# A change to a kernel

A Trainium2 kernel in raw Bass for eight cores. Each change is traced through the code before it is run; then its result is given, and at the end why.

## The inputs

From the reference program:

~~~python
kernel_name = 'mk_macaron_d1_jaxref_1024_852b52'
def setup_inputs(seed: int = 0):
    np.random.seed(seed)
    _w = jnp.asarray
    def _L0_attn_setup():
        import jax, jax.numpy as jnp
        import numpy as np
        N_HEAD = 16
        LATENT = 32
        def _rotate_half(x):
            xe = x[..., ::2]
            xo = x[..., 1::2]
            return jnp.stack((-xo, xe), axis=-1).reshape(x.shape)
        def _rope_tables(T, latent_dim, dtype):
            inv_freq = 1.0 / 10000.0 ** (jnp.arange(0, latent_dim, 2, dtype=jnp.float32) / latent_dim)
            t = jnp.arange(T, dtype=jnp.float32)
            freqs = jnp.outer(t, inv_freq)
            cos = jnp.repeat(jnp.cos(freqs), 2, axis=-1)[:, :latent_dim]
            sin = jnp.repeat(jnp.sin(freqs), 2, axis=-1)[:, :latent_dim]
            return (cos.astype(dtype), sin.astype(dtype))
        key = jax.random.key(seed)
        ks = jax.random.split(key, 14)
        C = 1024
        hd = C // N_HEAD
        L = LATENT
        s = 0.02
        return {'x': jax.random.normal(ks[0], (4, 2048, C), jnp.float32), 'c_attn_w': jax.random.normal(ks[1], (3 * C, C), jnp.float32) * s, 'c_attn_b': jnp.zeros((3 * C,), jnp.float32), 'q2l_w': jax.random.normal(ks[2], (L, hd), jnp.float32) * s, 'q2l_b': jnp.zeros((L,), jnp.float32), 'kv2l_w': jax.random.normal(ks[3], (L, hd), jnp.float32) * s, 'kv2l_b': jnp.zeros((L,), jnp.float32), 'l2o_w': jax.random.normal(ks[4], (hd, L), jnp.float32) * s, 'l2o_b': jnp.zeros((hd,), jnp.float32), 'wqk_w': jax.random.normal(ks[5], (L, L), jnp.float32) * s, 'wqk_b': jnp.zeros((L,), jnp.float32), 'cproj_w': jax.random.normal(ks[6], (C, C), jnp.float32) * s, 'cproj_b': jnp.zeros((C,), jnp.float32)}
    _L0_attn_in = _L0_attn_setup()
    def _L0_ffn_setup():
        import jax, jax.numpy as jnp
        import numpy as np
        R = 64
        key = jax.random.key(seed)
        k1, k2, k3 = jax.random.split(key, 3)
        B, S, D_IN, D_OUT = (8, 4096, 1024, 1024)
        x = jax.random.normal(k1, (B, S, D_IN), dtype=jnp.float32)
        weight = jax.random.normal(k2, (D_OUT, D_IN), dtype=jnp.float32) * (1.0 / np.sqrt(D_IN))
        disha = jax.random.normal(k3, (R, D_OUT), dtype=jnp.float32) * 0.01
        return {'x': x, 'weight': weight, 'disha': disha}
    _L0_ffn_in = _L0_ffn_setup()
    _d = {
        "L0_attn_x": _L0_attn_in["x"],
        "L0_attn_c_attn_w": _L0_attn_in["c_attn_w"],
        "L0_attn_c_attn_b": _L0_attn_in["c_attn_b"],
        "L0_attn_q2l_w": _L0_attn_in["q2l_w"],
        "L0_attn_q2l_b": _L0_attn_in["q2l_b"],
        "L0_attn_kv2l_w": _L0_attn_in["kv2l_w"],
        "L0_attn_kv2l_b": _L0_attn_in["kv2l_b"],
        "L0_attn_l2o_w": _L0_attn_in["l2o_w"],
        "L0_attn_l2o_b": _L0_attn_in["l2o_b"],
        "L0_attn_wqk_w": _L0_attn_in["wqk_w"],
        "L0_attn_wqk_b": _L0_attn_in["wqk_b"],
        "L0_attn_cproj_w": _L0_attn_in["cproj_w"],
        "L0_attn_cproj_b": _L0_attn_in["cproj_b"],
        "L0_ffn_weight": _L0_ffn_in["weight"],
        "L0_ffn_disha": _L0_ffn_in["disha"],
    }
    _x0 = _d["L0_attn_x"]
    _d["L0_attn_x"] = jax.random.normal(jax.random.fold_in(jax.random.key(seed), 1), (32, 2048, 1024), dtype=_x0.dtype)
    del _x0
    return _d
~~~

## The kernel

This version passes the check below. Parts that the changes do not touch are left out, as marked.

~~~python
import math
import numpy as np
import ml_dtypes
import contextlib
import concourse.bass as bass
import concourse.mybir as mybir
from concourse.bass_utils import run_bass_kernel_spmd
F32 = mybir.dt.float32
BF16 = mybir.dt.bfloat16
AF = mybir.ActivationFunctionType
ALU = mybir.AluOpType
AX = mybir.AxisListType
BF = ml_dtypes.bfloat16
N_CORES = 8
D = 1024
LAT = 32
T = 512
NXA = 6
NXC = 6
NX = NXA + NXC
NKV = 5
ISQL = 1.0 / math.sqrt(LAT)
EPS = 1e-5
class Counts:
    def __init__(self, known=None):
        self.known = known
        self.total = {}
        self.marks = {}
        self.seen = {}
        self.sems = {}
    def up(self, sem, key, by=1):
        self.total[sem] = self.total.get(sem, 0) + by
        self.marks[sem, key] = self.total[sem]
        return self.sems[sem], by
    def at(self, sem, key):
        return 1 if self.known is None else self.known.marks[sem, key]
    def wait_ge(self, eng, who, sem, key):
        v = self.at(sem, key)
        if self.known is not None and self.seen.get((who, sem), 0) < v:
            self.seen[who, sem] = v
            eng.wait_ge(self.sems[sem], v)
def _host_consts(seq):
    a = np.arange(0, LAT, 2, dtype=np.float32) / np.float32(LAT)
    inv = (np.float32(1.0) / (np.float32(10000.0) ** a)).astype(np.float32)
    t = np.arange(seq, dtype=np.float32)
    freqs = np.outer(t, inv).astype(np.float32)
    cos = np.repeat(np.cos(freqs), 2, axis=1)[:, :LAT]
    sin = np.repeat(np.sin(freqs), 2, axis=1)[:, :LAT]
    sgn = np.where(np.arange(LAT) % 2 == 0, 1.0, -1.0).astype(np.float32)
    cos4 = np.ascontiguousarray(np.tile(cos.T, (4, 1)))
    sin4 = np.ascontiguousarray(np.tile((sin * sgn[None, :]).T, (4, 1)))
    causal = (np.arange(128)[:, None] <= np.arange(128)[None, :]).astype(np.float32)
    ident = np.eye(128, dtype=np.float32)
    swap = ident[np.arange(128) ^ 1]
    headsum = np.zeros((128, 32), np.float32)
    for r in range(4):
        headsum[32 * r:32 * r + 32, r] = 1.0
    pick = np.zeros((128, 128), np.float32)
    pick[0] = 1.0
    pick[32] = 1.0
    consts = np.concatenate([causal, ident, swap, np.ones((128, 128), np.float32), pick, headsum], axis=1)
    return dict(cos4=cos4.astype(BF), sin4=sin4.astype(BF), consts=consts.astype(BF))
SEMS = (["pe_done", "dve_done", "act_done", "pool_done", "const_in", "small_in", "disha_in",
         "cpb_in", "rope_in", "xt_in"]
        + ["me_in%d" % i for i in range(8)]
        + ["xin%d" % i for i in range(NX)] + ["out%d" % i for i in range(NX)])
def build_program(bpc, seq):
    counted = Counts()
    _lay_down(bpc, seq, counted)
    final = Counts(counted)
    return _lay_down(bpc, seq, final)
def _ahead(n):
    o = [("st1", 0), ("st1", 1), ("F1", 0, 0), ("F1", 0, 1), ("st2", 0), ("F1", 1, 0), ("F1", 1, 1),
         ("ap2", 0), ("st1", 2), ("st2", 1), ("F1", 2, 0), ("T2", 0), ("F1", 2, 1), ("ap2", 1), ("st1", 3),
         ("st2", 2), ("F1", 3, 0), ("T2", 1), ("F1", 3, 1), ("ap2", 2), ("st2", 3)]
    if n == 0:
        o += [("T2", 2), ("ap2", 3), ("T2", 3)]
        for m in range(8):
            o += [("fold", m), ("QK", m)] + ([("R", m - 1)] if m > 0 else [])
            o += [("NQ",)] if m == 5 else []
        o += [("fold", 8), ("R", 7), ("fold", 9), ("NK",), ("fold", 10), ("MB",), ("fold", 11)]
        o += [("V", j) for j in range(4)] + [("fold", f) for f in range(12, 16)] + [("ceff",)]
    else:
        o += [("V", 0), ("T2", 2), ("ap2", 3), ("V", 1), ("T2", 3)]
        o += [("QK", 0), ("QK", 1), ("R", 0), ("QK", 2), ("R", 1), ("QK", 3), ("R", 2), ("QK", 4), ("R", 3),
              ("QK", 5), ("R", 4), ("NQ",), ("QK", 6), ("R", 5), ("QK", 7), ("R", 6), ("V", 2), ("R", 7), ("V", 3),
              ("NK",), ("MB",)]
    return [(k[0], n) + k[1:] for k in o]
def _behind(n):
    o = [("CP", 0, 0), ("CP", 0, 1), ("st3", 0), ("CP", 1, 0), ("CP", 1, 1), ("ap3", 0), ("st3", 1),
         ("CP", 2, 0), ("T3", 0), ("CP", 2, 1), ("ap3", 1), ("st3", 2), ("F2", 0, 0), ("T3", 1), ("F2", 0, 1),
         ("CP", 3, 0), ("CP", 3, 1), ("ap3", 2), ("st3", 3), ("F2", 1, 0), ("T3", 2), ("F2", 1, 1), ("ap3", 3),
         ("F2", 2, 0), ("T3", 3), ("F2", 2, 1), ("F2", 3, 0), ("F2", 3, 1)]
    return [(k[0], n) + k[1:] for k in o]
COST = {"F1": 8, "QK": 8, "V": 8, "F2": 8, "CP": 5, "R": 3, "T2": 4, "T3": 4, "NQ": 1, "NK": 1}
PARTS = {"F1": 4, "QK": 4, "V": 4, "F2": 4, "CP": 2}
def _split(o):
    out = []
    for k in o:
        n = PARTS.get(k[0], 1)
        out += [("part", k, p, n) for p in range(n - 1)] + [k]
    return out
def _share(k):
    u = k[1] if k[0] == "part" else k
    return COST.get(u[0], 0) / PARTS.get(u[0], 1)
def _cost(o):
    return sum(_share(k) for k in o)
def _weave(a, c):
    ta, tc = max(sum(COST.get(k[0], 0) for k in a), 1), max(sum(COST.get(k[0], 0) for k in c), 1)
    o, da, dc = [], 0, 0
    a, c = list(a), list(c)
    while a or c:
        if a and (not c or da / ta <= dc / tc):
            k = a.pop(0)
            da += COST.get(k[0], 0)
        else:
            k = c.pop(0)
            dc += COST.get(k[0], 0)
        o.append(k)
    return o
def _behind_of(s, nt, ns):
    if s == ns:
        return [ns - 1]
    if nt < 3:
        return [s - 1] if s >= 1 else []
    t = s % nt
    late = [] if t == 0 else [s - 2, s - 1] if t == nt - 1 else [s - 2]
    return [n for n in late if n >= 0]
def _plan(s, bpc, seq):
    nt = seq // T
    ns = bpc * nt
    behind = [k for n in (_behind_of(s, nt, ns) if s >= 0 else []) for k in _behind(n)]
    fill = _split(_weave(_ahead(s + 1) if s + 1 < ns else [], behind))
    if not 0 <= s < ns:
        return fill
    t = s % nt
    n = 4 * t + 4
    wide = [0.85 + 1.71 * (1 - max(0, c - 4 * t) / 4) for c in range(n)] * 4
    total, span = _cost(fill), sum(wide)
    o = [("S", s, 0)]
    done, i, past = 0, 0, 0
    def take(upto, most):
        nonlocal done, i
        first = done
        while i < len(fill) and done - first < most and done + _share(fill[i]) / 2 <= upto:
            done += _share(fill[i])
            o.append(fill[i])
            i += 1
    take(6, 6)
    for c in range(4 * n):
        past += wide[c] / (0.98 if behind else 0.94)
        if c + 1 < 4 * n:
            o.append(("S", s, c + 1))
        if c % n >= 4 * t or c % n == 0:
            take(total * past / span, 4)
        o.append(("PV", s, c))
        if c % n == n - 1:
            o.append(("end", s, c // n))
        if c + 1 < 4 * n:
            take(total * past / span, 999)
        if c % n == 0 and c > 0:
            o.append(("ymul", s, c // n - 1))
    o += fill[i:]
    o.append(("ymul", s, 3))
    return o
def _lay_down(bpc, seq, K):
    NT = seq // T
    NS = bpc * NT
    NSUB = 4 * NS
    nc = bass.Bass("TRN2", target_bir_lowering=False)
    def dram(name, shape, dt=F32, kind="ExternalInput"):
        return nc.dram_tensor(name, shape, dt, kind=kind).ap()
    d_x = dram("x", [bpc, seq, D])
    d_xT = dram("xT", [bpc, D, seq])
    d_out = dram("out", [bpc, seq, D], kind="ExternalOutput")
    d_wattn = dram("w_attn", [3 * D, D])
    d_cpT = dram("cprojT", [D, D])
    d_cpb = dram("cproj_b", [1, D])
    d_ffnT = dram("ffnT", [D, D])
    d_disha2 = dram("disha2", [128, D])
    NSM = 256 + 192 + 256 + 48 + 8
    d_smalls = dram("smalls", [128, NSM])
    d_bias3 = dram("bias3", [128, 3])
    d_cos4 = dram("cos4", [128, seq], BF16)
    d_sin4 = dram("sin4", [128, seq], BF16)
    d_consts = dram("consts", [128, 672], BF16)
    st = contextlib.ExitStack()
    def sb(name, shape, dt):
        return st.enter_context(nc.sbuf_tensor(name, shape, dt))
    x1_d = dram("x1_d", [NSUB, 128, D], kind="Internal")
    me_w = sb("me_w", [128, 8 * 1024], BF16)
    wqk_w = sb("wqk_w", [128, 8 * 1024], BF16)
    wv_w = sb("wv_w", [128, 8 * 512], BF16)
    cp_w = sb("cp_w", [128, 4 * 1024], BF16)
    c_eff = sb("c_eff", [64, 1024], BF16)
    x_sb = sb("x_sb", [128, NX * 1024], F32)
    xT_sb = sb("xT_sb", [128, 8 * T], BF16)
    ln_sb = sb("ln_sb", [128, 2 * 1024], BF16)
    lnT2 = sb("lnT2", [128, 8 * T], BF16)
    lnT3 = sb("lnT3", [128, 2 * 1024], BF16)
    u_sb = sb("u_sb", [128, 2 * T], BF16)
    w_sb = sb("w_sb", [128, 2 * T], BF16)
    sq_sb = sb("sq_sb", [128, 4 * T], BF16)
    q_sb = sb("q_sb", [128, 2 * 4 * T], BF16)
    k_sb = sb("k_sb", [128, NKV * 4 * T], BF16)
    v_sb = sb("v_sb", [128, NKV * 4 * T], BF16)
    PT = sb("PT", [128, 2 * 4 * T], BF16)
# ... lines 208 to 232 left out
    PS = st.enter_context(nc.psum_tensor("PS", [128, 4096], F32))
    PSB = PS.bitcast(BF16)
    causal, ident, swap = consts[:, 0:128], consts[:, 128:256], consts[:, 256:384]
    ones, pick, headsum = consts[:, 384:512], consts[:, 512:640], consts[:, 640:672]
    ROPE = ((smalls[:, 0:128], smalls[:, 128:256]), (ident, swap))
# ... lines 238 to 251 left out
    def bank(i, hi=512):
        return PS[:, 512 * i:512 * i + hi]
    def xa(i, lo=0, hi=1024):
        s = i % NXA
        return x_sb[:, 1024 * s + lo:1024 * s + hi]
    def xc(i, lo=0, hi=1024):
        s = NXA + i % NXC
        return x_sb[:, 1024 * s + lo:1024 * s + hi]
    for s in SEMS:
        K.sems[s] = st.enter_context(nc.semaphore(s))
    plan = [k for s in range(-1, NS + 1) for k in _plan(s, bpc, seq)]
    CHUNKS = [(k[1], k[2]) for k in plan if k[0] == "PV"]
    chunk_no = {k: i for i, k in enumerate(CHUNKS)}
    APPLY = [k for k in plan if k[0] in ("ap2", "ap3")]
    apply_no = {k: i for i, k in enumerate(APPLY)}
    def nchunk(n):
        return 4 * (n % NT) + 4
    step_of = {k: s for s in range(-1, NS + 1) for k in _plan(s, bpc, seq)}
    def copier(what, n):
        s = step_of[what, n, 0]
        return ("act", "act_done") if s < 0 or s >= NS or s % NT < 2 else ("dve", "dve_done")
    def emptied(k):
        if k[0] in ("T2", "T3"):
            return copier(k[0], k[1])[1], ("ev",) + k
        return "act_done" if k[0] == "R" else "dve_done", ("ev",) + k
    UNITS = [k for k in plan if k[0] in ("F1", "T2", "CP", "T3", "QK", "R", "NQ", "NK", "MB", "V", "F2")]
    unit_no = {k: i for i, k in enumerate(UNITS)}
    def dense(k):
        return 6 + unit_no[k] % 2
    SLAB = [4 + k % 8 for k in range(24)] + [6 + k % 6 for k in range(8)]
    def slab_use(k):
        for b in range(k - 1, -1, -1):
            if SLAB[b] == SLAB[k]:
                return b
        return None
    def caster(k):
        return ("dve", "dve_done") if k % 2 == 0 else ("act", "act_done")
    def sync_prog(sy):
        def part(i):
            n, j = divmod(i, 4)
            b, t = divmod(n, NT)
            return b, slice(T * t + 128 * j, T * t + 128 * j + 128)
        def load_x(i):
            b, rows = part(i)
            sy.dma_start(out=xa(i), in_=d_x[b, rows, :]).then_inc(*K.up("xin%d" % (i % NXA), i, 16))
        def load_rope(n):
            t = n % NT
            for dst, src in ((cos_sb, d_cos4), (sin_sb, d_sin4)):
                sy.dma_start(out=dst[:], in_=src[:, T * t:T * t + T]).then_inc(*K.up("rope_in", n, 16))
        def slab(k):
            before = slab_use(k)
            if before is not None:
                K.wait_ge(sy, "sync", caster(before)[1], ("cast", before))
            else:
                K.wait_ge(sy, "sync", "dve_done", ("me", min(7, SLAB[k] - 3)))
            src = d_wattn[128 * k:128 * k + 128, :] if k < 24 else d_cpT[128 * (k - 24):128 * (k - 24) + 128, :]
            sy.dma_start(out=x_sb[:, 1024 * SLAB[k]:1024 * SLAB[k] + 1024], in_=src).then_inc(
                *K.up("xin%d" % SLAB[k], ("slab", k), 16))
# ... lines 310 to 331 left out
        def keep_x1(i):
            K.wait_ge(sy, "sync", "dve_done", ("ev", "F1", i // 4, i % 4, 1))
            sy.dma_start(out=x1_d[i], in_=xa(i)).then_inc(*K.up("out%d" % (i % NXA), i, 16))
        def next_x(i):
            if i + NXA < NSUB:
                K.wait_ge(sy, "sync", "out%d" % (i % NXA), i)
                K.wait_ge(sy, "sync", "dve_done", ("ap2", i // 4, i % 4))
                load_x(i + NXA)
        def load_x1(i):
            s = NXA + i % NXC
            if i >= NXC:
                K.wait_ge(sy, "sync", "out%d" % s, i - NXC)
            else:
                K.wait_ge(sy, "sync", caster(last[s])[1], ("cast", last[s]))
            K.wait_ge(sy, "sync", "out%d" % (i % NXA), i)
            sy.dma_start(out=xc(i), in_=x1_d[i]).then_inc(*K.up("xin%d" % s, i, 16))
        def store(i):
            b, rows = part(i)
            K.wait_ge(sy, "sync", "dve_done", ("ev", "F2", i // 4, i % 4, 1))
            sy.dma_start(out=d_out[b, rows, :], in_=xc(i)).then_inc(*K.up("out%d" % (NXA + i % NXC), i, 16))
        for k in plan:
            if k[0] == "F1" and k[3] == 1:
                keep_x1(4 * k[1] + k[2])
            elif k[0] == "ap2":
                i = 4 * k[1] + k[2]
                next_x(i)
                if i < NXC:
                    load_x1(i)
            elif k[0] == "F2" and k[3] == 1:
                i = 4 * k[1] + k[2]
                if 0 < i and i - 1 + NXC < NSUB:
                    load_x1(i - 1 + NXC)
                store(i)
            elif k[0] == "QK" and k[2] == 7 and k[1] + 1 < NS:
                K.wait_ge(sy, "sync", "dve_done", ("ev", "QK", k[1], 7))
                load_rope(k[1] + 1)
        for j in range(min(NXC, NSUB)):
            K.marks["out%d" % (NXA + j), "last"] = K.total["out%d" % (NXA + j)]
            K.wait_ge(sy, "sync", "out%d" % (NXA + j), "last")
    def pool_prog(pool):
        pool.memset(mhalf[:], -0.5).then_inc(*K.up("pool_done", "const"))
        pool.memset(phalf[:], 0.5).then_inc(*K.up("pool_done", "const"))
        def load_xT(n):
            b, t = divmod(n, NT)
            if n > 0:
                K.wait_ge(pool, "pool", "pe_done", ("F1", n - 1, 3, 1))
            for h in range(2):
                pool.dma_start(out=xT3[:, 4 * h:4 * h + 4, :],
                               in_=d_xT[b, 512 * h:512 * h + 512, T * t:T * t + T].rearrange(
                                   "(d p) t -> p d t", p=128)).then_inc(*K.up("xt_in", n, 16))
        def rstd(what, n, j):
            i = 4 * (int(what[2]) - 1) + j
            f = 4.0 if what == "st1" else 1.0
            K.wait_ge(pool, "pool", "dve_done", (what, n, j))
            pool.tensor_scalar(vv[:, i:i + 1], mv[:, 2 * i + 1:2 * i + 2], f, f * EPS, ALU.mult,
                               ALU.add).then_inc(*K.up("pool_done", ("vv", what, n, j)))
            K.wait_ge(pool, "pool", "pool_done", ("vv", what, n, j))
            pool.tensor_tensor(rs[:, i:i + 1], vv[:, i:i + 1], mhalf[:], ALU.pow).then_inc(
                *K.up("pool_done", ("rs", what, n, j)))
        def square(n, m):
            K.wait_ge(pool, "pool", "act_done", ("ev", "R", n, m))
            if m >= 4:
                K.wait_ge(pool, "pool", "pe_done", ("NQ", n))
            elif n > 0:
                K.wait_ge(pool, "pool", "pe_done", ("NK", n - 1))
            src = qk_dst(n, m)
            pool.tensor_tensor(sq_sb[:, T * (m % 4):T * (m % 4) + T], src, src, ALU.mult).then_inc(
                *K.up("pool_done", ("sq", n, m)))
        def bound(n):
            K.wait_ge(pool, "pool", "dve_done", ("ev", "MB", n))
            pool.tensor_tensor(mroot[:], mx[:], phalf[:], ALU.pow).then_inc(*K.up("pool_done", ("mroot", n)))
            K.wait_ge(pool, "pool", "pool_done", ("mroot", n))
            if n >= 2:
                K.wait_ge(pool, "pool", "act_done", ("exp", n - 2, 4 * nchunk(n - 2) - 1))
            pool.tensor_scalar(bexp[:, 4 * (n % 2):4 * (n % 2) + 4], mroot[:], -1.0, None,
                               ALU.mult).then_inc(*K.up("pool_done", ("bexp", n)))
        load_xT(0)
        for k in plan:
            if k[0] in ("st1", "st2", "st3"):
                rstd(*k)
            elif k[0] == "R":
                square(*k[1:])
            elif k[0] == "MB":
                bound(k[1])
            elif k[0] == "F1" and k[2:] == (3, 1) and k[1] + 1 < NS:
                load_xT(k[1] + 1)
    def qk_dst(n, m):
        if m < 4:
            return q_sb[:, 2048 * (n % 2) + T * m:2048 * (n % 2) + T * m + T]
        return k_sb[:, 2048 * (n % NKV) + T * (m - 4):2048 * (n % NKV) + T * (m - 4) + T]
    def pe_prog(pe):
        def share(k, p, n):
            return range(8 * p // n, 8 * (p + 1) // n), start_unit(k) if p == 0 else dense(k)
        def start_unit(k):
            u = unit_no[k]
            if u >= 2:
                K.wait_ge(pe, "pe", *emptied(UNITS[u - 2]))
            return dense(k)
        def f1(n, j, h, p=3, of=4):
            ds, bk = share(("F1", n, j, h), p, of)
            K.wait_ge(pe, "pe", "xt_in", n)
            for d in ds:
                if n == 0:
                    K.wait_ge(pe, "pe", "dve_done", ("me", d))
                mm = pe.matmul(bank(bk), xT3[:, d, 128 * j:128 * j + 128],
                               me_w[:, 1024 * d + 512 * h:1024 * d + 512 * h + 512],
                               start=(d == 0), stop=(d == 7))
            if p == of - 1:
                mm.then_inc(*K.up("pe_done", ("F1", n, j, h)))
        def turn(what, n, j):
            bk = start_unit((what, n, j))
            ap = ("ap" + what[1], n, j)
            p = apply_no[ap] % 2
            K.wait_ge(pe, "pe", "dve_done", ap)
            for d in range(8):
                mm = pe.transpose(PSB4[:, bk, d, :], ln_sb[:, 1024 * p + 128 * d:1024 * p + 128 * d + 128], ident)
            mm.then_inc(*K.up("pe_done", (what, n, j)))
        def qk(n, m, p=3, of=4):
            ds, bk = share(("QK", n, m), p, of)
            for j in range(4):
                K.wait_ge(pe, "pe", *emptied(("T2", n, j)))
            if n == 0:
                K.wait_ge(pe, "pe", "act_done", ("fold", 2 * m))
                K.wait_ge(pe, "pe", "dve_done", ("fold", 2 * m + 1))
            for d in ds:
                mm = pe.matmul(bank(bk), wqk_w[:, 1024 * d + 128 * m:1024 * d + 128 * m + 128],
                               lnT2_3[:, d, :], start=(d == 0), stop=(d == 7))
            if p == of - 1:
                mm.then_inc(*K.up("pe_done", ("QK", n, m)))
        def rope(n, m):
            bk = start_unit(("R", n, m))
            K.wait_ge(pe, "pe", "dve_done", ("ev", "QK", n, m))
            for i, src in enumerate((u_sb, w_sb)):
                mm = pe.matmul(bank(bk), ROPE[m // 4][i], src[:, T * (m % 2):T * (m % 2) + T],
                               start=(i == 0), stop=(i == 1))
            mm.then_inc(*K.up("pe_done", ("R", n, m)))
        def norms(what, n):
            bk = start_unit((what, n))
            K.wait_ge(pe, "pe", "pool_done", ("sq", n, 3 if what == "NQ" else 7))
            for g in range(4):
                mm = pe.matmul(PS[32 * g:32 * g + 32, 512 * bk:512 * bk + 512], headsum,
                               sq_sb[:, T * g:T * g + T], start=True, stop=True, tile_position=(0, 32 * g))
            mm.then_inc(*K.up("pe_done", (what, n)))
        def spread(n):
            bk = start_unit(("MB", n))
            K.wait_ge(pe, "pe", "dve_done", ("diag", n))
            pe.matmul(bank(bk, 128), ones, diag[:], start=True, stop=True).then_inc(*K.up("pe_done", ("MB", n)))
        def value(n, j, p=3, of=4):
            ds, bk = share(("V", n, j), p, of)
            K.wait_ge(pe, "pe", *emptied(("T2", n, j)))
            if n == 0:
                K.wait_ge(pe, "pe", "act_done", ("fold", 22))
                K.wait_ge(pe, "pe", "dve_done", ("fold", 23))
            for d in ds:
                mm = pe.matmul(bank(bk), lnT2_3[:, d, 128 * j:128 * j + 128], wv_w[:, 512 * d:512 * d + 512],
                               start=(d == 0), stop=(d == 7))
            if p == of - 1:
                mm.then_inc(*K.up("pe_done", ("V", n, j)))
        def project(n, j, h, p=1, of=2):
            gs, bk = ((0, 1) if p == 0 else (2, 3)), start_unit(("CP", n, j, h)) if p == 0 else dense(("CP", n, j, h))
            K.wait_ge(pe, "pe", "dve_done", ("y", n, 3))
            if p == 0:
                pe.matmul(bank(bk), pick[0:64, :], c_eff[:, 512 * h:512 * h + 512], start=True, stop=False)
            for g in gs:
                mm = pe.matmul(bank(bk), y4[:, n % 3, g, 128 * j:128 * j + 128],
                               cp_w[:, 1024 * g + 512 * h:1024 * g + 512 * h + 512], start=False, stop=(g == 3))
            if p == of - 1:
                mm.then_inc(*K.up("pe_done", ("CP", n, j, h)))
        def f2(n, j, h, p=3, of=4):
            ds, bk = share(("F2", n, j, h), p, of)
            K.wait_ge(pe, "pe", *emptied(("T3", n, j)))
            for d in ds:
                mm = pe.matmul(bank(bk), lnT3_4[:, j % 2, d, :],
                               me_w[:, 1024 * d + 512 * h:1024 * d + 512 * h + 512],
                               start=(d == 0), stop=(d == 7))
            if p == of - 1:
                mm.then_inc(*K.up("pe_done", ("F2", n, j, h)))
        def scores(n, i):
            t = n % NT
            g, c = divmod(i, nchunk(n))
            off = max(0, 128 * (c - 4 * t))
            kt = (n - t + c // 4) % NKV
            e = chunk_no[n, i]
            if i == 0:
                K.wait_ge(pe, "pe", "act_done", ("ev", "R", n, 7))
            if e > 0:
                K.wait_ge(pe, "pe", "act_done", ("exp",) + CHUNKS[e - 1])
            for r in range(4):
                mm = pe.matmul(PS[:, 512 * r + off:512 * r + 512],
                               k_sb[32 * r:32 * r + 32, 2048 * kt + T * g + 128 * (c % 4):
                                    2048 * kt + T * g + 128 * (c % 4) + 128],
                               q_sb[32 * r:32 * r + 32, 2048 * (n % 2) + T * g + off:2048 * (n % 2) + T * g + T],
                               start=True, stop=True, tile_position=(32 * r, 0))
            mm.then_inc(*K.up("pe_done", ("S", n, i)))
        def values(n, i):
            t = n % NT
            g, c = divmod(i, nchunk(n))
            off = max(0, 128 * (c - 4 * t))
            kt = (n - t + c // 4) % NKV
            e = chunk_no[n, i]
            if c >= 4 * t:
                K.wait_ge(pe, "pe", "dve_done", ("mask", n, i))
                K.wait_ge(pe, "pe", "dve_done", ("ev", "V", n, c - 4 * t))
            else:
                K.wait_ge(pe, "pe", "act_done", ("exp", n, i))
            if c == 0 and e > 0:
                b = CHUNKS[e - 1]
                K.wait_ge(pe, "pe", "act_done", ("ln", b[0], b[1] // nchunk(b[0])))
                K.wait_ge(pe, "pe", "dve_done", ("yraw", b[0], b[1] // nchunk(b[0])))
            first, last = c == 0, c == nchunk(n) - 1
            for r in range(4):
                pe.matmul(PS[32 * r:32 * r + 32, 2048 + off:2560],
                          v_sb[:, 2048 * kt + 512 * (c % 4) + 128 * g + 32 * r:
                               2048 * kt + 512 * (c % 4) + 128 * g + 32 * r + 32],
                          PT4[:, e % 2, r, off:], start=first, stop=last, tile_position=(0, 32 * r))
            for r in range(4):
                mm = pe.matmul(PS[32 * r:32 * r + 32, 2560 + off:3072], ones[:, 0:32], PT4[:, e % 2, r, off:],
                               start=first, stop=last, tile_position=(0, 32 * r))
            mm.then_inc(*K.up("pe_done", ("PV", n, i)))
        def fold(f):
            for k in (2 * f, 2 * f + 1):
                K.wait_ge(pe, "pe", caster(k)[1], ("cast", k))
                if k < 24:
                    bk = 2 + k % 2
                    if k >= 2:
                        K.wait_ge(pe, "pe", caster(k - 1)[1], ("fold", k - 2))
                    else:
                        K.wait_ge(pe, "pe", "dve_done", "biases")
                    for c in range(8):
                        mm = pe.matmul(PS[:, 512 * bk + 64 * c:512 * bk + 64 * c + 64],
                                       wb[:, 1024 * (k % 4) + 128 * c:1024 * (k % 4) + 128 * c + 128],
                                       bd_q if k < 8 else bd_kv, start=True, stop=True)
                    mm.then_inc(*K.up("pe_done", ("fold", k)))
                    continue
                g, o = divmod(k - 24, 2)
                for h in range(2):
                    src = wb[:, 1024 * (k % 4) + 512 * h:1024 * (k % 4) + 512 * h + 512]
                    bk = 2 * (g % 2) + h
                    if o == 0 and g == 0:
                        K.wait_ge(pe, "pe", "dve_done", ("me", 7))
                    elif o == 0 and g == 1:
                        K.wait_ge(pe, "pe", "dve_done", ("fold", 23))
                        K.wait_ge(pe, "pe", "act_done", ("fold", 22))
                    elif o == 0:
                        K.wait_ge(pe, "pe", "dve_done", ("cpfold", g - 2, h))
                    pe.matmul(PS[64 * o:64 * o + 64, 512 * bk:512 * bk + 512], bd_l2o, src,
                              start=True, stop=True, tile_position=(0, 64 * o))
                    mm = pe.matmul(PS[0:1, 512 * (4 + h):512 * (4 + h) + 512], l2ob8[:, k - 24:k - 23], src,
                                   start=(k == 24), stop=False)
                mm.then_inc(*K.up("pe_done", ("fold", k)))
        def const_row():
            for g in range(4):
                for h in range(2):
                    K.wait_ge(pe, "pe", "dve_done", ("cpfold", g, h))
                    mm = pe.matmul(PS[0:1, 512 * (4 + h):512 * (4 + h) + 512], bv4[:, g:g + 1],
                                   cp_w[:, 1024 * g + 512 * h:1024 * g + 512 * h + 512],
                                   start=False, stop=(g == 3))
            mm.then_inc(*K.up("pe_done", "ceff"))
        DENSE = {"F1": f1, "QK": qk, "V": value, "F2": f2, "CP": project}
# ... lines 591 to 601 left out
        for k in plan:
            if k[0] == "S":
                scores(*k[1:])
            elif k[0] == "PV":
                values(*k[1:])
            elif k[0] == "part":
                DENSE[k[1][0]](*k[1][1:], k[2], k[3])
            elif k[0] == "F1":
                f1(*k[1:])
            elif k[0] in ("T2", "T3"):
                turn(*k)
            elif k[0] == "QK":
                qk(*k[1:])
            elif k[0] == "R":
                rope(*k[1:])
            elif k[0] in ("NQ", "NK"):
                norms(*k)
            elif k[0] == "MB":
                spread(k[1])
            elif k[0] == "V":
                value(*k[1:])
            elif k[0] == "CP":
                project(*k[1:])
            elif k[0] == "F2":
                f2(*k[1:])
            elif k[0] == "fold":
# ... lines 628 to 630 left out
    def turn_copy(eng, who, what, n, j):
        bk = dense((what, n, j))
        K.wait_ge(eng, who, "pe_done", (what, n, j))
        if what == "T2":
            if n > 0:
                K.wait_ge(eng, who, "pe_done", ("QK", n - 1, 7))
                K.wait_ge(eng, who, "pe_done", ("V", n - 1, 3))
            dst = lnT2_3[:, :, 128 * j:128 * j + 128]
        else:
            if j >= 2:
                K.wait_ge(eng, who, "pe_done", ("F2", n, j - 2, 1))
            elif n > 0:
                K.wait_ge(eng, who, "pe_done", ("F2", n - 1, j + 2, 1))
            dst = lnT3_4[:, j % 2, :, :]
        if who == "act":
            eng.activation(dst, PSB4[:, bk, :, :], AF.Copy).then_inc(*K.up("act_done", ("ev", what, n, j)))
        else:
            eng.tensor_copy(dst, PSB4[:, bk, :, :]).then_inc(*K.up("dve_done", ("ev", what, n, j)))
    def fold_dst(k):
        if k < 16:
            return wqk3[:, :, 64 * k:64 * k + 64]
        return wv3[:, :, 64 * (k - 16):64 * (k - 16) + 64]
    def fold_src(k):
        return PS3[:, 2 + k % 2, :].rearrange("p (d w) -> p d w", d=8)
    def cast_free(eng, who, k):
        K.wait_ge(eng, who, "xin%d" % SLAB[k], ("slab", k))
        if k >= 4:
            K.wait_ge(eng, who, "pe_done", ("fold", k - 4))
    def dve_prog(dve):
        def stats(what, n, j):
            i = 4 * n + j
            col = 4 * (int(what[2]) - 1) + j
            p = stats.count % 2
            x = xc if what == "st3" else xa
            if what == "st1":
                K.wait_ge(dve, "dve", "xin%d" % (i % NXA), i)
                if i > 0:
                    K.wait_ge(dve, "dve", "dve_done", stats.last)
            else:
                K.wait_ge(dve, "dve", "dve_done", ("ev", "F1" if what == "st2" else "CP", n, j, 1))
            for h in range(2):
                dve.bn_stats(bn6[:, 12 * p + 6 * h:12 * p + 6 * h + 6], x(i, 512 * h, 512 * h + 512)).then_inc(
# ... lines 673 to 679 left out
        def apply(what, n, j):
            i = 4 * n + j
            col = 4 * (int(what[2]) - 1) + j
            a = apply_no[what, n, j]
            K.wait_ge(dve, "dve", "pool_done", ("rs", "st" + what[2], n, j))
            if a >= 2:
                b = APPLY[a - 2]
                K.wait_ge(dve, "dve", "pe_done", ("T" + b[0][2], b[1], b[2]))
            dve.tensor_scalar(ln_sb[:, 1024 * (a % 2):1024 * (a % 2) + 1024], (xc if what == "ap3" else xa)(i), mv[:, 2 * col:2 * col + 1],
                              rs[:, col:col + 1], ALU.subtract, ALU.mult).then_inc(*K.up("dve_done", (what, n, j)))
        def f1_add(n, j, h):
            i = 4 * n + j
            k = ("F1", n, j, h)
            K.wait_ge(dve, "dve", "pe_done", k)
            K.wait_ge(dve, "dve", "pool_done", ("rs", "st1", n, j))
            x = xa(i, 512 * h, 512 * h + 512)
            dve.scalar_tensor_tensor(x, bank(dense(k)), rs[:, j:j + 1], x, ALU.mult, ALU.add).then_inc(
                *K.up("dve_done", ("ev",) + k))
        def cp_add(n, j, h):
            k = ("CP", n, j, h)
            K.wait_ge(dve, "dve", "pe_done", k)
            i = 4 * n + j
            K.wait_ge(dve, "dve", "xin%d" % (NXA + i % NXC), i)
            x = xc(i, 512 * h, 512 * h + 512)
            dve.tensor_tensor(x, bank(dense(k)), x, ALU.add).then_inc(*K.up("dve_done", ("ev",) + k))
        def f2_add(n, j, h):
            k = ("F2", n, j, h)
            K.wait_ge(dve, "dve", "pe_done", k)
            K.wait_ge(dve, "dve", "dve_done", ("ap3", n, j))
            x = xc(4 * n + j, 512 * h, 512 * h + 512)
            dve.scalar_tensor_tensor(x, bank(dense(k)), 0.5, x, ALU.mult, ALU.add).then_inc(
                *K.up("dve_done", ("ev",) + k))
        def rotate(n, m):
            k = ("QK", n, m)
            p = T * (m % 2)
            K.wait_ge(dve, "dve", "pe_done", k)
            K.wait_ge(dve, "dve", "rope_in", n)
            if m >= 2:
                K.wait_ge(dve, "dve", "pe_done", ("R", n, m - 2))
            elif n > 0:
                K.wait_ge(dve, "dve", "pe_done", ("R", n - 1, m + 6))
            for dst, tab in ((u_sb, cos_sb), (w_sb, sin_sb)):
                dve.scalar_tensor_tensor(dst[:, p:p + T], bank(dense(k)), bqk[:, m:m + 1], tab[:],
                                         ALU.add, ALU.mult).then_inc(*K.up("dve_done", ("ev",) + k))
        def norm_max(what, n):
            k = (what, n)
            K.wait_ge(dve, "dve", "pe_done", k)
            if n > 0:
                K.wait_ge(dve, "dve", "dve_done", ("diag", n - 1))
            dve.reduce_max((nq if what == "NQ" else nk)[:], bank(dense(k)), axis=AX.X).then_inc(
                *K.up("dve_done", ("ev",) + k))
            if what == "NK":
                K.wait_ge(dve, "dve", "dve_done", ("ev",) + k)
                if n % NT == 0:
                    dve.tensor_scalar(kmax[:], nk[:], 1e-15, None, ALU.max).then_inc(*K.up("dve_done", ("kmax", n)))
                else:
                    dve.tensor_tensor(kmax[:], kmax[:], nk[:], ALU.max).then_inc(*K.up("dve_done", ("kmax", n)))
                K.wait_ge(dve, "dve", "dve_done", ("kmax", n))
                dve.scalar_tensor_tensor(prod[:], nq[:], 1e-15, kmax[:], ALU.max, ALU.mult).then_inc(
                    *K.up("dve_done", ("prod", n)))
                if n > 0:
                    K.wait_ge(dve, "dve", "pe_done", ("MB", n - 1))
                K.wait_ge(dve, "dve", "dve_done", ("prod", n))
                dve.tensor_scalar(diag[:], ident, prod[:, 0:1], None, ALU.mult).then_inc(
                    *K.up("dve_done", ("diag", n)))
        def head_max(n):
            k = ("MB", n)
            K.wait_ge(dve, "dve", "pe_done", k)
            if n > 0:
                K.wait_ge(dve, "dve", "pool_done", ("mroot", n - 1))
            src = bank(dense(k), 128).rearrange("p (g w) -> p g w", g=4)[:, :, 0:4]
            dve.reduce_max(mx[:], src, axis=AX.X).then_inc(*K.up("dve_done", ("ev",) + k))
        def value_copy(n, j):
            k = ("V", n, j)
            K.wait_ge(dve, "dve", "pe_done", k)
            if n >= 2:
                K.wait_ge(dve, "dve", "pe_done", ("PV", n - 2, 4 * nchunk(n - 2) - 1))
            dst = v_sb[:, 2048 * (n % NKV) + 512 * j:2048 * (n % NKV) + 512 * j + 512]
            dve.tensor_copy(dst, bank(dense(k))).then_inc(*K.up("dve_done", ("ev",) + k))
        def mask(n, i):
            c = i % nchunk(n) - 4 * (n % NT)
            if c >= 0:
                e = chunk_no[n, i]
                sq = PT4[:, e % 2, :, 128 * c:128 * c + 128]
                K.wait_ge(dve, "dve", "act_done", ("exp", n, i))
                dve.tensor_tensor(sq, sq, causal.unsqueeze(1).to_broadcast([128, 4, 128]), ALU.mult).then_inc(
                    *K.up("dve_done", ("mask", n, i)))
        def y_copy(n, g):
            K.wait_ge(dve, "dve", "pe_done", ("PV", n, (g + 1) * nchunk(n) - 1))
            if n > 0 or g > 0:
                K.wait_ge(dve, "dve", "dve_done", ("y", n, g - 1) if g else ("y", n - 1, 3))
            dve.tensor_copy(yraw[:], bank(4)).then_inc(*K.up("dve_done", ("yraw", n, g)))
        def y_scale(n, g):
            K.wait_ge(dve, "dve", "act_done", ("rinv", n, g))
            K.wait_ge(dve, "dve", "dve_done", ("yraw", n, g))
            if n >= 3:
                K.wait_ge(dve, "dve", "pe_done", ("CP", n - 3, 3, 1))
            dve.tensor_tensor(y4[:, n % 3, g, :], yraw[:], r_sb[:], ALU.mult).then_inc(
                *K.up("dve_done", ("y", n, g)))
        def cast(k):
            cast_free(dve, "dve", k)
            dve.tensor_copy(wb[:, 1024 * (k % 4):1024 * (k % 4) + 1024],
                            x_sb[:, 1024 * SLAB[k]:1024 * SLAB[k] + 1024]).then_inc(*K.up("dve_done", ("cast", k)))
# ... lines 783 to 790 left out
                dve.tensor_copy(fold_dst(k), fold_src(k)).then_inc(*K.up("dve_done", ("fold", k)))
# ... lines 792 to 805 left out
                dve.tensor_copy(hi, row[0:1, :]).then_inc(*K.up("dve_done", ("chi", h)))
# ... lines 807 to 812 left out
            m = x_sb[:, 1024 * (3 + c):1024 * (4 + c)]
            dve.tensor_tensor(m, m, x_sb[:, 11 * 1024:12 * 1024], ALU.add).then_inc(*K.up("dve_done", ("mesum", c)))
        K.wait_ge(dve, "dve", "small_in", 0)
        dve.tensor_copy(smalls[:, 0:512], yraw[:]).then_inc(*K.up("dve_done", "smalls"))
        dve.tensor_copy(smalls[:, 512:NSM], r_sb[:, 0:NSM - 512]).then_inc(*K.up("dve_done", "smalls"))
        dve.tensor_scalar(wqkb[:], bias3[:, 2:3], ISQL, None, ALU.mult).then_inc(*K.up("dve_done", "wqkb"))
        dve.memset(c_eff[:], 0.0).then_inc(*K.up("dve_done", "czero"))
        K.wait_ge(dve, "dve", "pe_done", "biases")
        for r in range(4):
            row = slice(32 * r, 32 * r + 32)
            dve.tensor_scalar(bqk[row, 0:4], PS[row, 1024 + r:1024 + 16:4], bias3[row, 0:1], None,
                              ALU.add).then_inc(*K.up("dve_done", "biases"))
            dve.tensor_scalar(bqk[row, 4:8], PS[row, 1536 + 16 + r:1536 + 32:4], bias3[row, 1:2], None,
                              ALU.add).then_inc(*K.up("dve_done", "biases"))
            dve.tensor_scalar(bv4[row, :], PS[row, 1536 + 32 + r:1536 + 48:4], bias3[row, 1:2], None,
                              ALU.add).then_inc(*K.up("dve_done", "biases"))
        K.wait_ge(dve, "dve", "pe_done", "mesum")
        for c in range(8):
            m = x_sb[:, 1024 * (3 + c):1024 * (4 + c)]
            K.wait_ge(dve, "dve", "act_done", ("mecast", c))
            dve.scalar_tensor_tensor(me_w[:, 1024 * c:1024 * c + 1024], PS[:, 0:1024], -1.0 / D, m,
                                     ALU.mult, ALU.add).then_inc(*K.up("dve_done", ("me", c)))
        for k in plan:
            if k[0] in ("st1", "st2", "st3"):
                stats(*k)
            elif k[0] in ("ap2", "ap3"):
                apply(*k)
            elif k[0] == "F1":
                f1_add(*k[1:])
            elif k[0] in ("T2", "T3"):
                if copier(*k[0:2])[0] == "dve":
                    turn_copy(dve, "dve", *k)
            elif k[0] == "QK":
                rotate(*k[1:])
            elif k[0] in ("NQ", "NK"):
                norm_max(*k)
            elif k[0] == "MB":
                head_max(k[1])
            elif k[0] == "V":
                value_copy(*k[1:])
            elif k[0] == "CP":
                cp_add(*k[1:])
            elif k[0] == "F2":
                f2_add(*k[1:])
            elif k[0] == "S" and k[2] > 0:
                mask(k[1], k[2] - 1)
            elif k[0] == "PV" and k[2] == 4 * nchunk(k[1]) - 1:
                mask(*k[1:])
            elif k[0] == "end":
                y_copy(*k[1:])
            elif k[0] == "ymul":
                y_scale(*k[1:])
            elif k[0] == "fold":
                fold(k[2])
            elif k[0] == "ceff":
                const_row()
    def act_prog(act):
        def probs(n, i):
            t = n % NT
            g, c = divmod(i, nchunk(n))
            off = max(0, 128 * (c - 4 * t))
            e = chunk_no[n, i]
            K.wait_ge(act, "act", "pe_done", ("S", n, i))
            if i == 0:
                K.wait_ge(act, "act", "pool_done", ("bexp", n))
            if e >= 2:
                K.wait_ge(act, "act", "pe_done", ("PV",) + CHUNKS[e - 2])
            b = 4 * (n % 2) + g
            act.activation(PT4[:, e % 2, :, off:], PS3[:, 0:4, off:], AF.Exp, bias=bexp[:, b:b + 1]).then_inc(
                *K.up("act_done", ("exp", n, i)))
        def inverse(n, g):
            K.wait_ge(act, "act", "pe_done", ("PV", n, (g + 1) * nchunk(n) - 1))
            K.wait_ge(act, "act", "dve_done", ("y", n, g - 1) if g else ("y", n - 1, 3))
            act.activation(r_sb[:], bank(5), AF.Ln).then_inc(*K.up("act_done", ("ln", n, g)))
            K.wait_ge(act, "act", "act_done", ("ln", n, g))
            act.activation(r_sb[:], r_sb[:], AF.Exp, scale=-1.0).then_inc(*K.up("act_done", ("rinv", n, g)))
        def keep(n, m):
            k = ("R", n, m)
            K.wait_ge(act, "act", "pe_done", k)
            if n >= 2:
                K.wait_ge(act, "act", "pe_done", ("S", n - 2, 4 * nchunk(n - 2) - 1))
            if m < 4:
                act.activation(qk_dst(n, m), bank(dense(k)), AF.Identity, bias=wqkb[:, 0:1], scale=ISQL).then_inc(
                    *K.up("act_done", ("ev",) + k))
            else:
                act.activation(qk_dst(n, m), bank(dense(k)), AF.Copy).then_inc(*K.up("act_done", ("ev",) + k))
        def cast(k):
            cast_free(act, "act", k)
            act.activation(wb[:, 1024 * (k % 4):1024 * (k % 4) + 1024],
                           x_sb[:, 1024 * SLAB[k]:1024 * SLAB[k] + 1024], AF.Copy).then_inc(
                *K.up("act_done", ("cast", k)))
        def fold(f):
            if f == 0:
                cast(1)
            if f < 15:
                cast(2 * f + 3)
            if f < 12:
                k = 2 * f
                K.wait_ge(act, "act", "pe_done", ("fold", k))
                act.activation(fold_dst(k), fold_src(k), AF.Copy).then_inc(*K.up("act_done", ("fold", k)))
# ... lines 913 to 916 left out
        for k in plan:
            if k[0] == "S":
                probs(*k[1:])
            elif k[0] == "R":
                keep(*k[1:])
            elif k[0] in ("T2", "T3"):
                if copier(*k[0:2])[0] == "act":
                    turn_copy(act, "act", *k)
# ... lines 925 to 936 left out
def _prep_shared(inputs, seq):
    f = lambda k: np.asarray(inputs["L0_" + k], dtype=np.float32)
    q2l, kv2l, l2o, wqk = f("attn_q2l_w"), f("attn_kv2l_w"), f("attn_l2o_w"), f("attn_wqk_w")
    def blocks(m, k):
        out = np.zeros((m.shape[0] * k, m.shape[1] * k), np.float32)
        for i in range(k):
            out[m.shape[0] * i:m.shape[0] * (i + 1), m.shape[1] * i:m.shape[1] * (i + 1)] = m
        return out
    def rows(m):
        out = np.zeros((128, m.shape[1]), np.float32)
        out[0:m.shape[0]] = m
        return out
    wq = blocks(np.ascontiguousarray(wqk.T), 4)
    smalls = np.concatenate([
        wq, wq[np.arange(128) ^ 1], blocks(q2l.T, 2), blocks(kv2l.T, 2), blocks(l2o, 2),
        rows(np.tile(q2l.T, (1, 4))), rows(np.tile(kv2l.T, (1, 4))),
        rows(f("attn_c_attn_b").reshape(48, 64).T),
        np.tile(f("attn_l2o_b"), 16).reshape(8, 128).T], axis=1)
    bias3 = np.stack([np.tile(f("attn_q2l_b"), 4), np.tile(f("attn_kv2l_b"), 4),
                      np.tile(f("attn_wqk_b"), 4)], axis=1)
# ... lines 957 to 967 left out
def run(inputs, bpc, seq, n_cores):
# ... lines 969 to 973 left out
    for c in range(n_cores):
        m = dict(sh)
        m["x"] = np.ascontiguousarray(x[bpc * c:bpc * (c + 1)])
        m["xT"] = np.ascontiguousarray(x[bpc * c:bpc * (c + 1)].transpose(0, 2, 1))
        in_maps.append(m)
    res = run_bass_kernel_spmd(nc, in_maps, core_ids=list(range(n_cores)))
    return np.concatenate([np.asarray(r["out"]) for r in res.results], axis=0)
def kernel(**inputs):
    return run(inputs, bpc=4, seq=2048, n_cores=8)
~~~

## The check

Each version is built for the chip and then run in the instruction-level simulator with its race detector on. The run must end, and the outputs must be finite and agree with the reference within bounds. A version can fail by a data race, a semaphore race, a deadlock, NaN or inf, wrong values, a read of memory that it has not written, or a refusal by the build. The simulator fills memory that was never written with NaN and refuses most reads of bytes that still belong to an earlier tile.

## Change 1, to the kernel above

~~~diff
--- before.py
+++ after.py
@@ -69,9 +69,9 @@
     _lay_down(bpc, seq, counted)
     final = Counts(counted)
     return _lay_down(bpc, seq, final)
-def _ahead(n):
-    o = [("st1", 0), ("st1", 1), ("F1", 0, 0), ("F1", 0, 1), ("st2", 0), ("F1", 1, 0), ("F1", 1, 1),
-         ("ap2", 0), ("st1", 2), ("st2", 1), ("F1", 2, 0), ("T2", 0), ("F1", 2, 1), ("ap2", 1), ("st1", 3),
+def _ahead(n, ns):
+    o = [("F1", 0, 0), ("F1", 0, 1), ("st2", 0), ("F1", 1, 0), ("F1", 1, 1),
+         ("ap2", 0), ("st2", 1), ("F1", 2, 0), ("T2", 0), ("F1", 2, 1), ("ap2", 1),
          ("st2", 2), ("F1", 3, 0), ("T2", 1), ("F1", 3, 1), ("ap2", 2), ("st2", 3)]
     if n == 0:
         o += [("T2", 2), ("ap2", 3), ("T2", 3)]
@@ -81,18 +81,26 @@
         o += [("fold", 8), ("R", 7), ("fold", 9), ("NK",), ("fold", 10), ("MB",), ("fold", 11)]
         o += [("V", j) for j in range(4)] + [("fold", f) for f in range(12, 16)] + [("ceff",)]
     else:
-        o += [("V", 0), ("T2", 2), ("ap2", 3), ("V", 1), ("T2", 3)]
+        o += [("V", 0), ("T2", 2), ("ap2", 3), ("T2", 3)]
         o += [("QK", 0), ("QK", 1), ("R", 0), ("QK", 2), ("R", 1), ("QK", 3), ("R", 2), ("QK", 4), ("R", 3),
-              ("QK", 5), ("R", 4), ("NQ",), ("QK", 6), ("R", 5), ("QK", 7), ("R", 6), ("V", 2), ("R", 7), ("V", 3),
-              ("NK",), ("MB",)]
-    return [(k[0], n) + k[1:] for k in o]
+              ("QK", 5), ("R", 4), ("NQ",), ("QK", 6), ("R", 5), ("QK", 7), ("R", 6), ("V", 1), ("R", 7), ("V", 2),
+              ("NK",), ("V", 3), ("MB",)]
+    o = [(k[0], n) + k[1:] for k in o]
+    if n == 0:
+        o = [("st1", 0, j) for j in range(4)] + o + [("st1", 1, j) for j in range(4) if ns > 1]
+    elif n + 1 < ns:
+        for j, before in enumerate([("QK", n, 2), ("QK", n, 4), ("QK", n, 6), ("V", n, 1)]):
+            o.insert(o.index(before), ("st1", n + 1, j))
+    return o
 def _behind(n):
     o = [("CP", 0, 0), ("CP", 0, 1), ("st3", 0), ("CP", 1, 0), ("CP", 1, 1), ("ap3", 0), ("st3", 1),
          ("CP", 2, 0), ("T3", 0), ("CP", 2, 1), ("ap3", 1), ("st3", 2), ("F2", 0, 0), ("T3", 1), ("F2", 0, 1),
          ("CP", 3, 0), ("CP", 3, 1), ("ap3", 2), ("st3", 3), ("F2", 1, 0), ("T3", 2), ("F2", 1, 1), ("ap3", 3),
          ("F2", 2, 0), ("T3", 3), ("F2", 2, 1), ("F2", 3, 0), ("F2", 3, 1)]
     return [(k[0], n) + k[1:] for k in o]
-COST = {"F1": 8, "QK": 8, "V": 8, "F2": 8, "CP": 5, "R": 3, "T2": 4, "T3": 4, "NQ": 1, "NK": 1}
+TENSOR = {"F1": 8, "QK": 8, "V": 8, "F2": 8, "CP": 5, "R": 3, "T2": 4, "T3": 4, "NQ": 1, "NK": 1}
+VECTOR = {"st1": 6, "st2": 6, "st3": 6, "ap2": 3, "ap3": 3, "F1": 3, "QK": 6, "V": 3, "CP": 3, "F2": 3,
+          "NQ": 3, "NK": 4, "MB": 2}
 PARTS = {"F1": 4, "QK": 4, "V": 4, "F2": 4, "CP": 2}
 def _split(o):
     out = []
@@ -100,22 +108,24 @@
         n = PARTS.get(k[0], 1)
         out += [("part", k, p, n) for p in range(n - 1)] + [k]
     return out
-def _share(k):
+def _tensor(k):
     u = k[1] if k[0] == "part" else k
-    return COST.get(u[0], 0) / PARTS.get(u[0], 1)
-def _cost(o):
-    return sum(_share(k) for k in o)
+    return TENSOR.get(u[0], 0) / PARTS.get(u[0], 1)
+def _vector(k):
+    return VECTOR.get(k[0], 0)
+def _cost(k):
+    return _tensor(k) + 0.5 * _vector(k)
 def _weave(a, c):
-    ta, tc = max(sum(COST.get(k[0], 0) for k in a), 1), max(sum(COST.get(k[0], 0) for k in c), 1)
+    ta, tc = max(sum(map(_cost, a)), 1), max(sum(map(_cost, c)), 1)
     o, da, dc = [], 0, 0
     a, c = list(a), list(c)
     while a or c:
-        if a and (not c or da / ta <= dc / tc):
+        if a and (not c or da / ta <= 1.06 * dc / tc):
             k = a.pop(0)
-            da += COST.get(k[0], 0)
+            da += _cost(k)
         else:
             k = c.pop(0)
-            dc += COST.get(k[0], 0)
+            dc += _cost(k)
         o.append(k)
     return o
 def _behind_of(s, nt, ns):
@@ -130,34 +140,41 @@
     nt = seq // T
     ns = bpc * nt
     behind = [k for n in (_behind_of(s, nt, ns) if s >= 0 else []) for k in _behind(n)]
-    fill = _split(_weave(_ahead(s + 1) if s + 1 < ns else [], behind))
+    fill = _split(_weave(_ahead(s + 1, ns) if s + 1 < ns else [], behind))
     if not 0 <= s < ns:
         return fill
     t = s % nt
     n = 4 * t + 4
     wide = [0.85 + 1.71 * (1 - max(0, c - 4 * t) / 4) for c in range(n)] * 4
-    total, span = _cost(fill), sum(wide)
+    total, span = sum(map(_cost, fill)), sum(wide)
+    pace = 0.98 if behind else 0.94
     o = [("S", s, 0)]
     done, i, past = 0, 0, 0
-    def take(upto, most):
+    def take(upto, tensor=999, vector=999):
         nonlocal done, i
-        first = done
-        while i < len(fill) and done - first < most and done + _share(fill[i]) / 2 <= upto:
-            done += _share(fill[i])
+        while i < len(fill) and done + _cost(fill[i]) / 2 <= upto and tensor > 0 and vector > 0:
+            done += _cost(fill[i])
+            tensor -= _tensor(fill[i])
+            vector -= _vector(fill[i])
             o.append(fill[i])
             i += 1
-    take(6, 6)
+    take(9, tensor=6)
     for c in range(4 * n):
-        past += wide[c] / (0.98 if behind else 0.94)
+        past += wide[c]
+        upto = total * past / (span * pace)
         if c + 1 < 4 * n:
             o.append(("S", s, c + 1))
         if c % n >= 4 * t or c % n == 0:
-            take(total * past / span, 4)
+            take(upto, tensor=4)
         o.append(("PV", s, c))
         if c % n == n - 1:
             o.append(("end", s, c // n))
         if c + 1 < 4 * n:
-            take(total * past / span, 999)
+            take(upto, vector=2)
+            o.append(("mask", s, c + 1))
+            take(upto)
+        if c == 0:
+            o.insert(o.index(("S", s, 1)) + 1, ("mask", s, 0))
         if c % n == 0 and c > 0:
             o.append(("ymul", s, c // n - 1))
     o += fill[i:]
@@ -538,6 +555,8 @@
                 b = CHUNKS[e - 1]
                 K.wait_ge(pe, "pe", "act_done", ("ln", b[0], b[1] // nchunk(b[0])))
                 K.wait_ge(pe, "pe", "dve_done", ("yraw", b[0], b[1] // nchunk(b[0])))
+            if e == 0:
+                K.wait_ge(pe, "pe", "dve_done", ("y", -1, 3))
             first, last = c == 0, c == nchunk(n) - 1
             for r in range(4):
                 pe.matmul(PS[32 * r:32 * r + 32, 2048 + off:2560],
@@ -854,9 +873,7 @@
                 cp_add(*k[1:])
             elif k[0] == "F2":
                 f2_add(*k[1:])
-            elif k[0] == "S" and k[2] > 0:
-                mask(k[1], k[2] - 1)
-            elif k[0] == "PV" and k[2] == 4 * nchunk(k[1]) - 1:
+            elif k[0] == "mask":
                 mask(*k[1:])
             elif k[0] == "end":
                 y_copy(*k[1:])
~~~

### Trace

1. The diff, hunk by hunk.
 - `_ahead(n, ns)`: all `st1` leave the woven head. `st1(0,*)` goes first, `st1(1,*)` goes to the end of `_ahead(0)`, and later `st1(n+1,j)` go before `QK 2`, `QK 4`, `QK 6`, `V 1`. `V 1..3` move later. This touches mv, vv, rs, bn6 and the xa slots.
 - `COST` becomes `TENSOR` plus half of `VECTOR`. `_weave` uses the new cost and a factor 1.06, so the ahead/behind order changes: the `ln_sb` halves, banks 6 and 7, and xc.
 - `_plan`: `take` gets tensor and vector caps, and `mask` becomes its own plan item.
 - `values`: an extra wait on `("y", -1, 3)` when e == 0.
 - `dve_prog`: `mask` is dispatched from plan items.

2. Early `st1`: is the tile loaded? `st1(n+1,j)` reads tile 4n+4+j, whose load is issued by `next_x` at the `ap2` of tile 4n+j-2. For j=3 that is `ap2(n,1)`, and `ap2(n,1)` stands well before `("QK",n,2)`. At n=0 the items come after `ceff`. Tiles 6 and 7 come from `next_x(0)` and `next_x(1)`; between them `load_x1(0)` waits for `("cast", last[s])`, a cast in the folds, which are earlier in the plan. The initial load of tiles 4 and 5 is in left-out lines. Nothing printed contradicts it.

3. Early `st1`: are mv and rs still in use? `f1_add(n,j,h)` reads `rs[:, j:j+1]` after waiting for `("rs","st1",n,j)`, and it precedes `st1(n+1,j)` on the Vector queue. Pool rewrites rs only after `dve_done` for `("st1",n+1,j)`, a count that includes the increments of both `f1_add`. The mv read by Pool was finished when `f1_add` passed its wait. Closed by `K.wait_ge(pool, "pool", "dve_done", (what, n, j))`. The body of `stats` is partly left out, so bn6 reuse is not judged.

4. `mask` as an item. Chunk 0 is inserted right after `("S", s, 1)`. Chunk c+1 is appended after `PV c` and before the next iteration's `PV c+1`. With n=4 (t=0), masks 0 to 15 each appear once. `values` waits for `("mask", n, i)`; each mask waits for its exp, whose `S` is earlier in the plan. The order is sound.

5. The new wait `("y", -1, 3)`: the same key is already used by `inverse` at n=0, g=0, so some left-out line marks it. It can only delay the first `PV`.

6. Weave and `ln_sb`. `apply` number a writes half a % 2 and waits for the transpose of `APPLY[a - 2]`:
 `b = APPLY[a - 2]` and `K.wait_ge(dve, "dve", "pe_done", ("T" + b[0][2], b[1], b[2]))`.
 Question: does that transpose always stand earlier in the plan? This depends on the weave, so the weave is run by hand for s=2: t=2, `_behind_of` gives [0], ahead is `_ahead(3, 16)`.

7. Costs: F1 9.5, V 9.5, F2 9.5, QK 11, CP 6.5, R 3, T2/T3 4, st 3, ap 1.5, NQ 2.5, NK 3, MB 1.
 Ahead total: F1 76 + st2 12 + ap2 6 + T2 16 + V 38 + QK 88 + R 24 + 2.5 + 3 + 1 + st1 12 = 278.5.
 Behind total: CP 52 + st3 12 + ap3 6 + T3 16 + F2 76 = 162.
 The test `da / ta <= 1.06 * dc / tc` becomes da <= 1.8223 dc.

8. da before each ahead item: ap2 0 41, st2 1 42.5, F1(2,0) 45.5, T2 0 55, F1(2,1) 59, ap2 1 68.5, st2 2 70, F1(3,0) 73, T2 1 82.5, F1(3,1) 86.5, ap2 2 96, st2 3 97.5, V0 100.5, T2 2 110, ap2 3 114, T2 3 115.5, QK0 119.5.
 dc after each behind item: CP(1,0) 22.5, CP(1,1) 29, ap3 0 30.5, st3 1 33.5, CP(2,0) 40, T3 0 44, CP(2,1) 50.5, ap3 1 52, st3 2 55, F2(0,0) 64.5, T3 1 68.5.

9. Merged:
 - dc 22.5 (limit 41.0018): ap2 0. dc 29 (52.8): st2 1, F1(2,0).
 - ap3 0, dc 30.5 (55.6): T2 0. st3 1, dc 33.5 (61.0): F1(2,1).
 - CP(2,0), dc 40 (72.9): ap2 1, st2 2. T3 0, dc 44 (80.2): F1(3,0).
 - CP(2,1), dc 50.5 (92.0): T2 1, F1(3,1). ap3 1, dc 52 (94.8): nothing.
 - st3 2, dc 55 (100.2): ap2 2, st2 3; V0 at 100.5 is refused.
 - F2(0,0), dc 64.5 (117.5): V0, T2 2, ap2 3, T2 3; QK0 refused.
 - T3 1 comes only now.

10. Apply order: ap2 0, ap3 0, ap2 1, ap3 1, ap2 2, ap2 3. Back two: ap2 1 needs T2 0 (earlier), ap3 1 needs T3 0 (earlier), ap2 2 needs T2 1 (earlier). ap2 3 needs T3 1, which stands after both ap2 3 and T2 3. So half a % 2 still holds ap3 1's rows when ap2 3 is reached.

11. Can T3 1 still run? The PE program follows the plan, so `turn("T2",3,3)` comes before `turn("T3",0,1)`. The first has `K.wait_ge(pe, "pe", "dve_done", ap)` with ap = ("ap2",3,3). The Vector queue stands at that ap2, waiting for `pe_done` at the count of T3(0,1). `pe_done` is raised in PE program order, so that count cannot arrive until PE passes T2(3,3). The Trainium skill's tensor page lets only LDWEIGHTS be pulled ahead; matmuls stay in program order, and a semaphore wait heads the queue anyway. Cycle: Vector waits for PE, PE waits for Vector.

12. Could the plan change this afterwards? `_split` adds parts only in front of F1, QK, V, F2 and CP, and `take` pops `fill` in order, so the relative order stays. `K.seen` skips a wait only if an equal or higher count was already seen; T3(0,1)'s count is later than any Vector has waited for there.

13. Does the earlier weave have this? Old totals were 202 and 120, limit 1.683 dc. ap2 2 had da 72, needing dc 42.8, reached only after T3 1 (dc 46). The cycle was absent there, so the new costs and factor create it. With factor 1.00 the limit at dc 64.5 would be 110.9, below ap2 3's 114.

14. Other steps: s=5, 6 pairs repeat, since t=2 at s=6 and t=1 at s=5 both have one behind set and the same 278.5. At s=14, `_ahead(15)` lacks st1: 266.5 gives a limit of 112.5, and ap2 3 then follows T3 1. The first meeting is s=2.

15. Weighing: the `mask` move closes on printed lines; the `st1` move and the new wait rest in part on left-out lines, and nothing printed contradicts them. The `ln_sb` cycle at s=2 follows from printed arithmetic and in-order queues, with no dependence on timing. The forecast is that the run stops with Vector at ap2(3,3) and PE at T2(3,3).

Verdict before the run: it deadlocks (chance of passing: 4 in 100).

### Result

The version passed the check. It also gave the right result on a Trainium2 chip.

## Why change 1 passed

A near version deadlocked:

~~~text
DeadlockException: Deadlock detected!
simulate(): machine quiescent with 5 timeline(s) still parked — deadlock:
  Core 0: DVE waits for SP, SP waits for DVE.
  Core 0: DVE is stuck at I-878 (EventSemaphore, just before kernel.py:693): xin4 (Sem122) is 32 and must be >= 64. SP I-98 (DMACopy, kernel.py:327) would add 16, but comes 1 instruction after I-97, where SP is stuck; 10 more instructions would add to it.
  Core 0: SP is stuck at I-97 (EventSemaphore, just before kernel.py:327): dve_done (Sem101) is 79 and must be >= 85. DVE I-880 (BNStats, kernel.py:693) would add 1, but comes 2 instructions after I-878, where DVE is stuck; 1974 more instructions would add to it.
[cut]
~~~

From that version to this one:

~~~diff
--- before.py
+++ after.py
@@ -82,13 +82,13 @@
         o += [("V", j) for j in range(4)] + [("fold", f) for f in range(12, 16)] + [("ceff",)]
     else:
-        o += [("V", 0), ("T2", 2), ("ap2", 3), ("V", 1), ("T2", 3)]
+        o += [("V", 0), ("T2", 2), ("ap2", 3), ("T2", 3)]
         o += [("QK", 0), ("QK", 1), ("R", 0), ("QK", 2), ("R", 1), ("QK", 3), ("R", 2), ("QK", 4), ("R", 3),
-              ("QK", 5), ("R", 4), ("NQ",), ("QK", 6), ("R", 5), ("QK", 7), ("R", 6), ("V", 2), ("R", 7), ("V", 3),
-              ("NK",), ("MB",)]
+              ("QK", 5), ("R", 4), ("NQ",), ("QK", 6), ("R", 5), ("QK", 7), ("R", 6), ("V", 1), ("R", 7), ("V", 2),
+              ("NK",), ("V", 3), ("MB",)]
     o = [(k[0], n) + k[1:] for k in o]
     if n == 0:
-        o = [("st1", 0, j) for j in range(4)] + o
-    for j, before in enumerate([("QK", n, 2), ("QK", n, 5), ("QK", n, 7), ("V", n, 3)]):
-        if n + 1 < ns:
+        o = [("st1", 0, j) for j in range(4)] + o + [("st1", 1, j) for j in range(4) if ns > 1]
+    elif n + 1 < ns:
+        for j, before in enumerate([("QK", n, 2), ("QK", n, 4), ("QK", n, 6), ("V", n, 1)]):
             o.insert(o.index(before), ("st1", n + 1, j))
     return o
@@ -121,5 +121,5 @@
     a, c = list(a), list(c)
     while a or c:
-        if a and (not c or da / ta <= dc / tc):
+        if a and (not c or da / ta <= 1.06 * dc / tc):
             k = a.pop(0)
             da += _cost(k)
@@ -141,5 +141,5 @@
     ns = bpc * nt
     behind = [k for n in (_behind_of(s, nt, ns) if s >= 0 else []) for k in _behind(n)]
-    fill = _weave(_split(_ahead(s + 1, ns)) if s + 1 < ns else [], _split(behind))
+    fill = _split(_weave(_ahead(s + 1, ns) if s + 1 < ns else [], behind))
     if not 0 <= s < ns:
         return fill
@@ -167,6 +167,4 @@
         if c % n >= 4 * t or c % n == 0:
             take(upto, tensor=4)
-        if c == 4 * n - 1:
-            o.append(("mask", s, c))
         o.append(("PV", s, c))
         if c % n == n - 1:
~~~

The easiest place to break was `st1(1,0)`, which reads tile 4 from the `x_sb` slot that also stages weight slabs. `SLAB` puts slabs 0, 8 and 16 on slot 4, so tile 4's load is the fourth increment: 4 × 16 = 64, the value in the message. The line that keeps it right is `o = [("st1", 0, j) for j in range(4)] + o + [("st1", 1, j) for j in range(4) if ns > 1]`: tile 4 is asked for only after every fold.

The near version inserted `st1(1,0)` before `("QK", 0, 2)`, among the folds. DVE waited for xin4 >= 64 with 32 there, slabs 0 and 8. Each slab on slot 4 waits for the cast of the slab before it, so SP's next copy to that slot, I-98, is slab 16. It would raise xin4, but the wait in front of it, I-97, wants dve_done 85, which is `("cast", 8)`: `slab_use(16)` is 8 and `caster(8)` is DVE. DVE stands at 79, so that cast comes after the blocked statistics. The rule comes from the code and the message: both queues stop at their own wait.

The `ln_sb` rotation also holds. At s = 2 the order is ap2 0, ap2 1, ap3 0, ap2 2, ap2 3, ap3 1, and each apply's transpose from two back precedes it.

The trace in hindsight. Step 7 went wrong: "F1 9.5, V 9.5, F2 9.5, QK 11, CP 6.5". It took `TENSOR` whole. `_cost` calls `_tensor`, which returns `TENSOR.get(u[0], 0) / PARTS.get(u[0], 1)` even for an unsplit unit, and `_weave` receives unsplit ones. The costs are F1, V and F2 3.5, QK 5, CP 4.

Ahead is 158.5, behind 94, the factor 1.787. T2 2 (da 56) follows T3 0 (dc 31.5, limit 56.3). ap2 3 (da 60) follows CP(2,1) (dc 35.5, limit 63.45), before ap3 1. Its predecessor two back is ap3 0, whose T3 0 is already placed.

Steps 8 to 11 and the finding fall with it. So do step 13's claim that the new costs create a cycle, and step 14's 278.5, which is 158.5, and 266.5, which is 146.5. At s = 14 ap2 3 comes right after ap3 1 and before T3 1, and the apply two back is ap2 2, whose T2 2 is already placed, so no step has the cycle that step 14 first met at s = 2. Step 2 noted the safe place after `ceff` without counting slot 4's shared loads.

To carry over. When a change reweights a static schedule, evaluate the cost function exactly as called, divisors included, before replaying the merge. When it moves a read of a staging slot earlier, count every load that shares the slot and check that the reading engine does not owe a release to one of them.
